# A change to a kernel

A Trainium2 kernel in raw Bass. Each change is traced through the code before it is run; then its result is given, and at the end why.

## The inputs

From the reference program:

~~~python
kernel_name = 'mk_pixart_seq_d1_seqx_r4_4d4d7d'
~~~

The reference program's inputs, by name, type and shape:

~~~text
x: float32 [4, 1024, 256]
cond_1024: float32 [4, 256]
ctx_768: float32 [4, 77, 192]
L0_xcond_ln1_w: float32 [256]
L0_xcond_ln1_b: float32 [256]
L0_xcond_g1_w: float32 [256, 256]
L0_xcond_g1_b: float32 [256]
L0_xcond_b1_w: float32 [256, 256]
L0_xcond_b1_b: float32 [256]
L0_xcond_ln2_w: float32 [256]
L0_xcond_ln2_b: float32 [256]
L0_xcond_g2_w: float32 [256, 256]
L0_xcond_g2_b: float32 [256]
L0_xcond_b2_w: float32 [256, 256]
L0_xcond_b2_b: float32 [256]
L0_xcond_sa_wq: float32 [256, 1024]
L0_xcond_sa_wkv: float32 [256, 2048]
L0_xcond_sa_wo: float32 [1024, 256]
L0_xcond_sa_bo: float32 [256]
L0_xcond_ca_lnc_w: float32 [192]
L0_xcond_ca_lnc_b: float32 [192]
L0_xcond_ca_wq: float32 [256, 1024]
L0_xcond_ca_wkv: float32 [192, 2048]
L0_xcond_ca_wo: float32 [1024, 256]
L0_xcond_ca_bo: float32 [256]
L0_xcond_ff_w1: float32 [256, 1024]
L0_xcond_ff_b1: float32 [1024]
L0_xcond_ff_w2: float32 [1024, 256]
L0_xcond_ff_b2: float32 [256]
~~~

## The kernel

This version passes the check below. Parts that the changes do not touch are left out, as marked.

~~~python
from contextlib import ExitStack
import numpy as np
import concourse.bass as bass
from concourse import mybir
F32 = mybir.dt.float32
F16 = mybir.dt.float16
ALU = mybir.AluOpType
ACT = mybir.ActivationFunctionType
AX_X = mybir.AxisListType.X
P = 128
B, N, D = 4, 1024, 256
M, DC = 77, 192
H, DH = 16, 64
MID = H * DH
HID = 4 * D
PAIRS = H // 2
TT = N // P
KD = D // P
KM = MID // P
HALF = N // 2
DH2 = 2 * DH
EPS = 1e-5
WS = 64.0
MS = 64.0
def clear_semaphores(nc, sems):
    nc.all_engine_barrier()
    nc.clear_and_free_semaphores(sems)
    nc.all_engine_barrier()
def prepare(nc, tag, consts, x_src, cond, norm, weights, xT_hi, xT_lo, context=None):
    lnw, lnb, gw, gb, bw, bb = norm
    with ExitStack() as ctx:
        def sb(name, shape, dt=F32):
            return ctx.enter_context(nc.sbuf_tensor(f"{tag}_{name}", shape, dt))
        sems = []
        ctx.callback(clear_semaphores, nc, sems)
        def sem(name):
            sems.append(nc.alloc_semaphore(f"{tag}_{name}"))
            return sems[-1]
# ... lines 39 to 56 left out
        ps_gate = ctx.enter_context(nc.psum_tensor(f"{tag}_gate", [P, 2, KD, B], F32))
        ps_t = [ctx.enter_context(nc.psum_tensor(f"{tag}_t{i}", [P, HALF], F32)) for i in range(4)]
# ... lines 59 to 61 left out
        s_x = [sem(f"s_x{b}") for b in range(B)]
# ... lines 63 to 73 left out
        VARIANCE, STEPS = 3, 8
        first_w = [0, 0] + [len(weights) * n // (B - 1) for n in range(1, B)]
        if context is not None:
# ... lines 77 to 84 left out
            ps_c = [ctx.enter_context(nc.psum_tensor(f"{tag}_c{k}", [P, HALF], F32)) for k in range(2)]
# ... lines 86 to 88 left out
        def _(sp):
            x_v = x_src.rearrange("b (t p) d -> b p t d", p=P)
            sp.dma_start(xs[:, 0], x_v[0]).then_inc(s_x[0], 16)
            sp.dma_start(ident[:], consts["identity"]).then_inc(s_ident, 16)
            for k in range(KD):
# ... lines 94 to 100 left out
            for b in range(1, B):
                sp.dma_start(xs[:, b], x_v[b]).then_inc(s_x[b], 16)
            if context is not None:
                sp.dma_start(cs[:], c_src.rearrange("b m d -> m b d")).then_inc(s_c, 16)
# ... lines 105 to 112 left out
        def _(pool):
            for b in range(B):
                for n in range(4):
                    k, h = n // 2, n % 2
                    pool.wait_ge(s_hi, 4 * b + n + 1)
                    pool.tensor_tensor(xT_lo[:, b, k, h * HALF:(h + 1) * HALF], xn[:, n, :],
                                       xT_hi[:, b, k, h * HALF:(h + 1) * HALF], ALU.subtract).then_inc(s_lo, 1)
        @block.scalar
        def _(act):
            def deviations(i):
                rows, tiles = (P, TT) if i < B else (M, B)
                at = (slice(0, rows), i, slice(0, tiles))
                act.wait_ge(s_stat, STEPS * i + VARIANCE)
                act.activation(root[at], var[at], ACT.Sqrt).then_inc(s_root, 1)
            def normalise(b):
                act.wait_ge(s_stat, STEPS * (b + 1))
                for t in range(TT):
                    ins = act.activation(xs[:, b, t, :], xs[:, b, t, :], ACT.Identity, bias=shift[:, b, t:t + 1],
                                         scale=rstd[:, b, t:t + 1])
                ins.then_inc(s_xc, 1)
# ... lines 133 to 183 left out
        def _(dve):
            def variances(i, source, tiles, rows):
                for t in range(tiles):
                    ins = dve.bn_stats(stats[0:rows, i, t, :], source[:, t, :])
                ins.then_inc(s_stat, 1)
                dve.wait_ge(s_stat, STEPS * i + 1)
                for t in range(tiles):
                    ins = dve.bn_aggr(mv[0:rows, i, t, :], stats[0:rows, i, t, :])
                ins.then_inc(s_stat, 1)
                dve.wait_ge(s_stat, STEPS * i + 2)
                dve.tensor_scalar(var[0:rows, i, 0:tiles], mv[0:rows, i, 0:tiles, 1], EPS, None,
                                  ALU.add).then_inc(s_stat, 1)
# ... lines 196 to 215 left out
                def wide(i, n):
                    return cols[:, i:i + n, :].rearrange("p i (k a) -> p (i k) a", a=1).broadcast_to([P, n * KD, B])
# ... lines 218 to 227 left out
            def context_norm():
                dve.wait_ge(s_c, 48)
                variances(B, cs, B, M)
                reciprocals(B, B, M)
                dve.wait_ge(s_stat, STEPS * (B + 1))
                for b in range(B):
                    ins = dve.tensor_scalar(cs[:, b, :], cs[:, b, :], mv[0:M, B, b, 0:1], rstd[0:M, B, b:b + 1],
                                            ALU.subtract, ALU.mult)
                ins.then_inc(s_cn, 1)
                for i, op in enumerate((ALU.mult, ALU.add)):
                    dve.wait_ge(s_cn, i + 1)
                    dve.tensor_tensor(cs[:], cs[:], crow[:, i:i + 1, :].broadcast_to([M, B, DC]), op).then_inc(s_cn, 1)
            def weights_low(b):
                for n in range(first_w[b], first_w[b + 1]):
                    src, w_hi, w_lo = weights[n]
                    rows = min(P, src.shape[0])
                    dve.wait_ge(s_whi, n + 1)
                    dve.scalar_tensor_tensor(out=w_lo[0:rows], in0=staged[0:rows, n, :], scalar=WS,
                                             in1=w_hi[0:rows], op0=ALU.mult, op1=ALU.subtract).then_inc(s_wlo, 1)
# ... lines 247 to 253 left out
            for b in range(2):
                dve.wait_ge(s_x[b], 16)
                variances(b, xs[:, b], TT, P)
                reciprocals(b, TT, P)
            tables()
            for b in range(B):
                if b + 2 < B:
                    dve.wait_ge(s_x[b + 2], 16)
                    variances(b + 2, xs[:, b + 2], TT, P)
                for n in range(4):
# ... lines 264 to 280 left out
def pair_at(j):
    if isinstance(j, int):
        return j // PAIRS % B, bass.ds(j % PAIRS * P, P)
    return (j >> 3) & (B - 1), bass.ds((j & (PAIRS - 1)) * P, P)
def split_product(pe, out, k_tiles, lhs, rhs, lhs_at, rhs_at, start=True, stop=True):
    terms = [(k, a, b) for k in k_tiles for a, b in ((0, 0), (1, 0), (0, 1))]
    for i, (k, a, b) in enumerate(terms):
        ins = pe.matmul(out, lhs[a][lhs_at(k)], rhs[b][rhs_at(k)], start=(start and i == 0),
                        stop=(stop and i == len(terms) - 1))
    return ins
def output_projection(pe, o_hi, o_lo, wo, ps_y, s_y, s_yr, b, s_ot, parts):
    o, last = (o_hi, o_lo), KM - 1
    def product(t, ks, start, stop):
        ts = slice(t * P, (t + 1) * P)
        return split_product(pe, ps_y[t % 4], ks, o, wo, lambda k: (slice(None), k, ts),
                             lambda k: (slice(None), k, slice(None)), start, stop)
# ... lines 297 to 301 left out
            pe.wait_ge(s_ot, 1 + parts * (KM * b + last) + 1)
        product(t, (last,), False, True).then_inc(s_y, 1)
    pe.wait_ge(s_ot, 1 + parts * KM * (b + 1))
    for t in range(4, TT):
        pe.wait_ge(s_yr, 1 + TT * b + t - 3)
        product(t, range(KM), True, True).then_inc(s_y, 1)
def self_attention(nc, consts, x_src, x_dst, bo, xT, wq, wk, wv, wo):
    NK = N // P
    MAXB = 4 * TT
    STEP_MAX = {1: range(0, 6), 2: range(6, 11), 3: range(11, 16), 4: range(16, 22), 5: range(22, 27),
                6: range(27, 32)}
    ident16, ropeC, ropeS, ones32 = consts["ident16"], consts["ropeC"], consts["ropeS"], consts["ones32"]
    with ExitStack() as ctx:
        def sb(name, shape, dt=F32):
            return ctx.enter_context(nc.sbuf_tensor(f"sa_{name}", shape, dt))
        def ps(name, shape):
            return ctx.enter_context(nc.psum_tensor(f"sa_{name}", shape, F32))
        def sem(name):
            return ctx.enter_context(nc.semaphore(f"sa_{name}"))
        q_hh = sb("q_hh", [P, 2, 2, N], F16)
# ... lines 322 to 327 left out
        lo = sb("lo", [P, 2, N], F16)
        v_pair = sb("v_pair", [P, 2, NK, P])
        probs = sb("probs", [P, 2, 2, N])
        acc = sb("acc", [P, 2, N])
# ... lines 332 to 335 left out
        xr = sb("xr", [P, TT, D])
# ... lines 337 to 346 left out
        s_x = sem("s_x")
        s_xb = sem("s_xb")
        s_swap = [sem("s_swapk"), sem("s_swapq")]
        s_stack = [sem("s_stackk"), sem("s_stackq")]
# ... lines 351 to 356 left out
        s_kq_r = sem("s_kq_r")
# ... lines 358 to 379 left out
        s_out = sem("s_out")
        block = ctx.enter_context(nc.Block())
        x_v = x_src.rearrange("b (t p) d -> b p t d", p=P)
        y_v = x_dst.rearrange("b (t p) d -> b p t d", p=P)
        @block.sync
        def _(sp):
            def swap(j):
                for i in range(2):
                    sp.wait_ge(s_kq_r, 4 * j + 2 * i + 2)
                    sp.dma_start(swp[0:P:2, i, :], raw[1:P:2, i, :]).then_inc(s_swap[i], 16)
                    sp.dma_start(swp[1:P:2, i, :], raw[0:P:2, i, :]).then_inc(s_swap[i], 16)
            def stack(j, par):
                for i in range(2):
                    sp.wait_ge(s_hi, 2 * j + i + 1)
                    for x in range(2):
                        mine = hi[DH * x:DH * x + DH, i, :]
                        first, second = ((k_hl[0:DH], k_h1[0:DH]), (q_hh[0:DH], q_hh[DH:P]))[i]
                        sp.dma_start(first[:, par, x, :], mine).then_inc(s_stack[i], 16)
                        sp.dma_start(second[:, par, x, :], mine).then_inc(s_stack[i], 16)
                    sp.wait_ge(s_lo, 2 * j + i + 1)
                    for x in range(2):
                        dst = (k_hl[DH:P], q_lm[0:DH])[i]
                        sp.dma_start(dst[:, par, x, :], lo[DH * x:DH * x + DH, i, :]).then_inc(s_stack[i], 16)
            sp.dma_start(bo_row[:, 0, :], bo.partition_broadcast(P)).then_inc(s_bo, 16)
            swap(0)
            sp.wait_ge(s_init, 4)
            stack(0, 0)
            swap(1)
            for b in range(B):
                if b >= 1:
                    sp.wait_ge(s_out, 16 * b)
                sp.dma_start(xr[:], x_v[b]).then_inc(s_x, 16)
                with sp.Fori(0, PAIRS // 2) as pp:
                    for par in range(2):
                        g = b * PAIRS + pp * 2 + par
                        sp.wait_ge(s_st, 1 + 2 * NK * g)
                        stack(g + 1, 1 - par)
                        swap(g + 2)
                sp.wait_ge(s_yr, 1 + TT * b + TT)
                sp.dma_start(y_v[b], xr[:]).then_inc(s_out, 16)
            sp.wait_ge(s_out, 16 * B)
            for i in range(2):
                sp.wait_ge(s_swap[i], 32 * (B * PAIRS + 2))
                sp.wait_ge(s_stack[i], 96 * (B * PAIRS + 1))
        @block.gpsimd
        def _(pool):
            def rotate(j, i, table):
                pool.wait_ge(s_swap[i], 32 * j + 32)
                if table == 0:
                    pool.tensor_tensor(raw[:, i, :], raw[:, i, :], ropeC[:, :], ALU.mult).then_inc(s_cos, 1)
                else:
                    pool.tensor_tensor(swp[:, i, :], swp[:, i, :], ropeS[:, :], ALU.mult).then_inc(s_sin, 1)
            def low(j, i):
                pool.wait_ge(s_hi, 2 * j + i + 1)
                pool.wait_ge(s_stack[i], 96 * j)
                pool.tensor_tensor(lo[:, i, :], raw[:, i, :], hi[:, i, :], ALU.subtract).then_inc(s_lo, 1)
            def add_probs(g, kt):
                pool.wait_ge(s_p, 1 + 2 * NK * g + 2 * kt + 1)
                if kt == 1:
                    before = probs[:, 0, 0, :]
                else:
                    before = acc[:, 0, :]
                    pool.wait_ge(s_acc0, (NK - 1) * g + kt - 1)
                pool.tensor_tensor(acc[:, 0, :], before, probs[:, kt % 2, 0, :], ALU.add).then_inc(s_acc0, 1)
            for i in range(2):
                rotate(1, i, 0)
                rotate(1, i, 1)
            for i in range(2):
                low(1, i)
            pool.wait_ge(s_bo, 16)
            with pool.Fori(0, B) as b:
                with pool.Fori(0, PAIRS) as p:
                    g = b * PAIRS + p
                    for kt in range(1, NK):
                        add_probs(g, kt)
                        if kt <= 4:
                            rotate(g + 2, (kt - 1) // 2, (kt - 1) % 2)
                        elif kt <= 6:
                            low(g + 2, kt - 5)
                pool.wait_ge(s_x, 16 * b + 16)
                pool.tensor_tensor(xr[:], xr[:], bo_row[:].broadcast_to([P, TT, D]), ALU.add).then_inc(s_xb, 1)
        @block.tensor
        def _(pe):
            def project(j, first):
                b, cols = pair_at(j)
                for i, w in enumerate((wk, wq)):
                    for c in range(2):
                        if i == 0:
                            for s, v in first(c):
                                pe.wait_ge(s, v)
                        else:
                            pe.wait_ge(s_kq_r, 4 * j + c + 1)
                        split_product(pe, ps_turn[c][:, :], range(KD), w, xT, lambda k: (slice(None), k, cols),
                                      lambda k, c=c: (slice(None), b, k, slice(c * HALF, (c + 1) * HALF)))\
                            .then_inc(s_kq_w, 1)
            def project_v(j):
                b, cols = pair_at(j)
                for c in range(2):
                    for q in range(4):
                        ks = slice((4 * c + q) * P, (4 * c + q + 1) * P)
                        ins = split_product(pe, ps_turn[c][:, q * P:(q + 1) * P], range(KD), xT, wv,
                                            lambda k, ks=ks: (slice(None), b, k, ks),
                                            lambda k: (slice(None), k, cols))
                    ins.then_inc(s_v_w, 1)
            def max_block(j, par, n):
                if n >= 2:
                    pe.wait_ge(s_max_r, MAXB * j + n - 1)
                x, t, c = n // (2 * TT), n // 2 % TT, n % 2
                pe.matmul(ps_turn[c][:, :], q_hh[:, par, x, t * P:(t + 1) * P],
                          k_hl[:, par, x, c * HALF:(c + 1) * HALF], start=True, stop=True).then_inc(s_max_w, 1)
            def max_rows(j, x):
                pe.wait_ge(s_z, 2 * j + x + 1)
                for c in range(2):
                    if x == 0:
                        pe.wait_ge(s_max_r, MAXB * (j + 1) - 1 + c)
                    else:
                        pe.wait_ge(s_row_r, 4 * j + c + 1)
                    for q in range(4):
                        ins = pe.matmul(ps_turn[c][0:DH + 1, q * P:(q + 1) * P], zcol[:, x, 4 * c + q, :],
                                        ident16[:, :], start=True, stop=True)
                    ins.then_inc(s_row_w, 1)
            def scores(par, x, kt, c):
                cs, ks = slice(c * HALF, (c + 1) * HALF), slice(kt * P, (kt + 1) * P)
                pe.matmul(ps_s[x][:, cs], k_hl[:, par, x, ks], q_hh[:, par, x, cs], start=True, stop=False)
                return pe.matmul(ps_s[x][:, cs], k_h1[:, par, x, ks], q_lm[:, par, x, cs], start=False, stop=True)
            def values(par, kt, c):
                cs = slice(c * HALF, (c + 1) * HALF)
                for x in range(2):
                    ins = pe.matmul(ps_o[DH * x:DH * x + DH, cs], v_pair[:, par, kt, DH * x:DH * x + DH],
                                    probs[:, kt % 2, x, cs], start=(kt == 0), stop=(kt == NK - 1))
                return ins
            project(0, lambda c: ())
            for c in range(2):
                pe.wait_ge(s_kq_r, 3 + c)
            project_v(0)
            project(1, lambda c: ((s_v_r, c + 1),))
            for i in range(2):
                pe.wait_ge(s_stack[i], 96)
            pe.wait_ge(s_kq_r, 8)
            for n in range(MAXB):
                max_block(0, 0, n)
            max_rows(0, 0)
            max_rows(0, 1)
            pe.sem_inc(s_st, 1)
            with pe.Fori(0, B) as b:
                with pe.Fori(0, PAIRS // 2) as pp:
                    for par in range(2):
                        g = b * PAIRS + pp * 2 + par
                        pe.wait_ge(s_yr, 1 + TT * b)
                        pe.wait_ge(s_row_r, 4 * (g + 1))
                        for kt in range(NK):
                            blocks = STEP_MAX.get(kt, ())
                            if kt == 1:
                                for i in range(2):
                                    pe.wait_ge(s_stack[i], 96 * (g + 2))
                                pe.wait_ge(s_kq_r, 4 * (g + 3))
                            for x in range(2):
                                if kt == 0:
                                    pe.wait_ge(s_p, 1 + 2 * NK * g)
                                else:
                                    pe.wait_ge(s_p, 1 + 2 * NK * g + 2 * (kt - 1) + x + 1)
                                for c in range(2):
                                    ins = scores(par, x, kt, c)
                                    if c == 1:
                                        ins.then_inc(s_st, 1)
                                    if 2 * x + c < len(blocks):
                                        max_block(g + 1, 1 - par, blocks[2 * x + c])
                            if kt == 0:
                                pe.wait_ge(s_sum_r, 1 + 2 * g)
                                project_v(g + 1)
                                project(g + 2, lambda c: ((s_v_r, 2 * (g + 1) + c + 1),))
                            else:
                                pe.wait_ge(s_p, 1 + 2 * NK * g + 2 * kt)
                                if kt == 1:
                                    pe.wait_ge(s_oev, 1 + g)
                                    pe.wait_ge(s_v_r, 2 * (g + 1))
                                for c in range(2):
                                    ins = values(par, kt - 1, c)
                                    if c == 1:
                                        ins.then_inc(s_pv, 1)
                                    if 4 + c < len(blocks):
                                        max_block(g + 1, 1 - par, blocks[4 + c])
                            if kt == 6:
                                max_rows(g + 1, 0)
                        max_rows(g + 1, 1)
                        pe.wait_ge(s_p, 1 + 2 * NK * (g + 1))
                        for c in range(2):
                            ins = values(par, NK - 1, c)
                        ins.then_inc(s_pv, 1)
                        pe.wait_ge(s_acc0, (NK - 1) * (g + 1))
                        pe.wait_ge(s_acc1, (NK - 1) * (g + 1))
                        for c in range(2):
                            pe.wait_ge(s_row_r, 4 * (g + 1) + 3 + c)
# ... lines 573 to 578 left out
        def _(act):
            def evacuate_kq(j, i, c):
                act.wait_ge(s_kq_w, 4 * j + 2 * i + c + 1)
                act.activation(raw[:, i, c * HALF:(c + 1) * HALF], ps_turn[c][:, :], ACT.Copy,
                               scale=1.0 / WS).then_inc(s_kq_r, 1)
            def evacuate_v(j, par):
                for c in range(2):
                    act.wait_ge(s_v_w, 2 * j + c + 1)
                    act.activation(v_pair[:, par, 4 * c:4 * c + 4, :],
                                   ps_turn[c].rearrange("p (a b) -> p a b", b=P), ACT.Copy,
                                   scale=1.0 / WS).then_inc(s_v_r, 1)
            def high(j, i):
                act.wait_ge(s_rot, 2 * j + i + 1)
                act.activation(hi[:, i, :], raw[:, i, :], ACT.Copy).then_inc(s_hi, 1)
            def row(j, par, x):
                for c in range(2):
                    act.wait_ge(s_row_w, 4 * j + 2 * x + c + 1)
                    act.activation(q_lm[DH:DH + 1, par, x, c * HALF:(c + 1) * HALF], ps_turn[c][DH:DH + 1, :],
                                   ACT.Copy).then_inc(s_row_r, 1)
            def exponentials(g, kt, x):
                act.wait_ge(s_st, 1 + 2 * NK * g + 2 * kt + x + 1)
                if kt >= 2:
                    act.wait_ge(s_pv, NK * g + kt - 1)
                    act.wait_ge((s_acc0, s_acc1)[x], (NK - 1) * g + max(1, kt - 2))
                act.activation(probs[:, kt % 2, x, :], ps_s[x][:, :], ACT.Exp, scale=float(DH) ** -0.5).then_inc(s_p, 1)
            act.sem_inc(s_p, 1)
# ... lines 605 to 616 left out
            act.wait_ge(s_init, 4)
            row(0, 0, 0)
            for i in range(2):
                act.wait_ge(s_stack[i], 96)
                high(1, i)
            row(0, 0, 1)
            with act.Fori(0, B) as b:
                with act.Fori(0, PAIRS // 2) as pp:
                    for par in range(2):
                        g = b * PAIRS + pp * 2 + par
                        p = pp * 2 + par
                        for kt in range(NK):
                            exponentials(g, kt, 0)
                            exponentials(g, kt, 1)
                            if kt == 0:
                                evacuate_v(g + 1, 1 - par)
                                for i in range(2):
                                    act.wait_ge(s_lo, 2 * (g + 1) + i + 1)
                                    for c in range(2):
                                        evacuate_kq(g + 2, i, c)
                            if kt in (3, 5):
                                i = (kt - 3) // 2
                                act.wait_ge(s_stack[i], 96 * (g + 2))
                                high(g + 2, i)
                            if kt == 6:
                                row(g + 1, 1 - par, 0)
                        row(g + 1, 1 - par, 1)
                        act.wait_ge(s_pv, NK * (g + 1))
                        act.wait_ge(s_ot, 1 + 2 * g)
                        act.activation(o_pair[:], ps_o[:], ACT.Copy).then_inc(s_oev, 1)
                        for c in range(2):
                            act.wait_ge(s_sum_w, 2 * g + c + 1)
                            act.activation(inv[:, c * HALF:(c + 1) * HALF], ps_turn[c][:, :], ACT.Copy).then_inc(s_sum_r, 1)
        @block.vector
        def _(dve):
            def rotated(j, i):
                dve.wait_ge(s_sin, 2 * j + i + 1)
                dve.wait_ge(s_cos, 2 * j + i + 1)
                dve.tensor_tensor(raw[:, i, :], raw[:, i, :], swp[:, i, :], ALU.add).then_inc(s_rot, 1)
            def maximum(j, n):
                x, t, c = n // (2 * TT), n // 2 % TT, n % 2
                dve.wait_ge(s_max_w, MAXB * j + n + 1)
                dve.reduce_max(mx[:, x, c, t:t + 1], ps_turn[c][:, :], AX_X).then_inc(s_max_r, 1)
                if n % (2 * TT) == 2 * TT - 1:
                    dve.wait_ge(s_max_r, MAXB * j + n + 1)
                    dve.tensor_tensor(mc[:, x, :], mx[:, x, 0, :], mx[:, x, 1, :], ALU.max).then_inc(s_mc, 1)
                    dve.wait_ge(s_mc, 2 * j + x + 1)
                    dve.tensor_scalar(zcol[:, x, :, DH], mc[:, x, :], -1.0 / MS, None, ALU.mult).then_inc(s_z, 1)
            def add_probs(g, kt):
                dve.wait_ge(s_p, 1 + 2 * NK * g + 2 * kt + 2)
                if kt == 1:
                    before = probs[:, 0, 1, :]
                else:
                    before = acc[:, 1, :]
                    dve.wait_ge(s_acc1, (NK - 1) * g + kt - 1)
                dve.tensor_tensor(acc[:, 1, :], before, probs[:, kt % 2, 1, :], ALU.add).then_inc(s_acc1, 1)
            dve.sem_inc(s_ot, 1)
# ... lines 674 to 679 left out
            for i in range(2):
                dve.wait_ge(s_swap[i], 32)
                dve.tensor_tensor(raw[:, i, :], raw[:, i, :], ropeC[:, :], ALU.mult).then_inc(s_cos, 1)
                dve.tensor_tensor(swp[:, i, :], swp[:, i, :], ropeS[:, :], ALU.mult).then_inc(s_sin, 1)
                rotated(0, i)
            for i in range(2):
                dve.wait_ge(s_hi, i + 1)
                dve.tensor_tensor(lo[:, i, :], raw[:, i, :], hi[:, i, :], ALU.subtract).then_inc(s_lo, 1)
            for n in range(MAXB // 2):
                maximum(0, n)
            rotated(1, 0)
            rotated(1, 1)
            for n in range(MAXB // 2, MAXB):
                maximum(0, n)
            with dve.Fori(0, B) as b:
                with dve.Fori(0, PAIRS) as p:
                    g = b * PAIRS + p
                    for kt in range(1, NK):
                        blocks = STEP_MAX.get(kt, ())
                        for n in blocks[:4]:
                            maximum(g + 1, n)
                        if kt >= 2:
                            add_probs(g, kt - 1)
                        for n in blocks[4:]:
                            maximum(g + 1, n)
                        if kt in (3, 5):
                            rotated(g + 2, (kt - 3) // 2)
                    add_probs(g, NK - 1)
                    for c in range(2):
                        n, cs = 2 * g + c + 1, slice(c * HALF, (c + 1) * HALF)
                        dve.wait_ge(s_sum_r, 1 + n)
                        dve.reciprocal(inv[:, cs], inv[:, cs]).then_inc(s_inv, 1)
                        dve.wait_ge(s_inv, n)
                        dve.wait_ge(s_oev, 1 + g + 1)
                        dve.tensor_tensor(o_pair[:, cs], o_pair[:, cs], inv[:, cs], ALU.mult).then_inc(s_div, 1)
                        dve.wait_ge(s_div, n)
# ... lines 716 to 719 left out
                for t in range(TT):
                    dve.wait_ge(s_y, TT * b + t + 1)
                    dve.scalar_tensor_tensor(out=xr[:, t, :], in0=ps_y[t % 4], scalar=1.0 / WS, in1=xr[:, t, :],
                                             op0=ALU.mult, op1=ALU.add).then_inc(s_yr, 1)
def project_context(nc, consts, cT, wk, wv, k_hh, k_lo, v_all):
    ropeC, ropeS = consts["ropeC"], consts["ropeS"]
    PH = PAIRS // 2
    with ExitStack() as ctx:
        def sb(name, shape, dt=F32):
            return ctx.enter_context(nc.sbuf_tensor(f"cv_{name}", shape, dt))
        sems = []
        ctx.callback(clear_semaphores, nc, sems)
        def sem(name):
            sems.append(nc.alloc_semaphore(f"cv_{name}"))
            return sems[-1]
# ... lines 735 to 739 left out
        banks = [ctx.enter_context(nc.psum_tensor(f"cv_bank{i}", [P, HALF], F32)) for i in range(8)]
# ... lines 741 to 750 left out
        s_stack = sem("s_stack")
        block = ctx.enter_context(nc.Block())
        def half(n):
            return slice(n * PH, (n + 1) * PH)
        @block.sync
        def _(sp):
# ... lines 757 to 760 left out
            for n in range(2):
                sp.wait_ge(s_hi, n + 1)
                for x in range(2):
                    for dst in (k_hh[0:DH], k_hh[DH:P]):
                        sp.dma_start(dst[:, half(n), x], hi[DH * x:DH * x + DH, half(n)]).then_inc(s_stack, 16)
                sp.wait_ge(s_lo, n + 1)
                for x in range(2):
                    sp.dma_start(k_lo[:, half(n), x], lo[DH * x:DH * x + DH, half(n)]).then_inc(s_stack, 16)
            sp.wait_ge(s_stack, 16 * 12)
        @block.tensor
        def _(pe):
            for pair in range(PAIRS):
                split_product(pe, banks[pair][:, 0:B * M].rearrange("p (b m) -> p b m", m=M), range(KD), wk, cT,
                              lambda k: (slice(None), k, slice(pair * P, (pair + 1) * P)),
                              lambda k: (slice(None), slice(None), k, slice(0, M))).then_inc(s_k_w, 1)
            for n in range(2 * B):
                b, cs = n // 2, slice(n % 2 * HALF, (n % 2 + 1) * HALF)
                pe.wait_ge(s_k_r, n + 1)
                split_product(pe, banks[n][0:M, :], range(KD), cT, wv, lambda k: (slice(None), b, k, slice(0, M)),
                              lambda k: (slice(None), k, cs)).then_inc(s_v_w, 1)
# ... lines 781 to 796 left out
            def rows(buffer, n):
                return buffer[:, half(n)].rearrange("p a b m -> p (a b) m")
            def table(rope):
                return rope[:, 0:M].rearrange("p (a m) -> p a m", a=1).broadcast_to([P, PH * B, M])
# ... lines 801 to 812 left out
def cross_attention(nc, consts, x_src, x_dst, bo, xT, k_hh, k_lo, v_all, wq, wo):
    ropeC, ropeS = consts["ropeC"], consts["ropeS"]
    with ExitStack() as ctx:
        def sb(name, shape, dt=F32):
            return ctx.enter_context(nc.sbuf_tensor(f"ca_{name}", shape, dt))
        def ps(name, shape):
            return ctx.enter_context(nc.psum_tensor(f"ca_{name}", shape, F32))
        def sem(name):
            return ctx.enter_context(nc.semaphore(f"ca_{name}"))
# ... lines 822 to 836 left out
        xr = sb("xr", [P, TT, D])
# ... lines 838 to 845 left out
        s_x = sem("s_x")
        s_xb = sem("s_xb")
        s_swap = [sem(f"s_swap{par}") for par in range(2)]
        s_stack = [sem(f"s_stack{par}") for par in range(2)]
# ... lines 850 to 872 left out
        s_out = sem("s_out")
        block = ctx.enter_context(nc.Block())
        x_v = x_src.rearrange("b (t p) d -> b p t d", p=P)
        y_v = x_dst.rearrange("b (t p) d -> b p t d", p=P)
        @block.sync
        def _(sp):
            def swap(j, par):
                sp.wait_ge(s_q_r, 2 * j + 2)
                sp.dma_start(swp[0:P:2, par, :], raw[1:P:2, par, :]).then_inc(s_swap[par], 16)
                sp.dma_start(swp[1:P:2, par, :], raw[0:P:2, par, :]).then_inc(s_swap[par], 16)
            def stack(j, par):
                sp.wait_ge(s_hi, j + 1)
                for x in range(2):
                    sp.dma_start(q_hl[0:DH, par, x, :], hi[DH * x:DH * x + DH, :]).then_inc(s_stack[par], 16)
                sp.wait_ge(s_lo, j + 1)
                for x in range(2):
                    sp.dma_start(q_hl[DH:P, par, x, :], lo[DH * x:DH * x + DH, :]).then_inc(s_stack[par], 16)
            sp.dma_start(bo_row[:, 0, :], bo.partition_broadcast(P)).then_inc(s_bo, 16)
            sp.dma_start(ident[:], consts["identity"]).then_inc(s_ident, 16)
            swap(0, 0)
            swap(1, 1)
            stack(0, 0)
            stack(1, 1)
            swap(2, 0)
            for b in range(B):
                if b >= 1:
                    sp.wait_ge(s_out, 16 * b)
                sp.dma_start(xr[:], x_v[b]).then_inc(s_x, 16)
                with sp.Fori(0, PAIRS // 2) as pp:
                    for par in range(2):
                        g = b * PAIRS + pp * 2 + par
                        stack(g + 2, par)
                        swap(g + 3, 1 - par)
                sp.wait_ge(s_yr, 1 + TT * b + TT)
                sp.dma_start(y_v[b], xr[:]).then_inc(s_out, 16)
            sp.wait_ge(s_out, 16 * B)
            for par in range(2):
                sp.wait_ge(s_swap[par], 32 * (B * PAIRS // 2 + 2 - par))
                sp.wait_ge(s_stack[par], 64 * (B * PAIRS // 2 + 1))
        @block.gpsimd
        def _(pool):
            def rotate(j, par, used=None):
                if used is not None:
                    pool.wait_ge(s_lo, used)
                pool.wait_ge(s_q_r, 2 * j + 2)
                pool.tensor_tensor(rot[:, par, :], raw[:, par, :], ropeC[:, :], ALU.mult).then_inc(s_cos, 1)
                pool.wait_ge(s_swap[par], 32 * (j >> 1) + 32)
                pool.tensor_tensor(swp[:, par, :], swp[:, par, :], ropeS[:, :], ALU.mult).then_inc(s_sin, 1)
            def normalise(j, par):
                pool.wait_ge(s_inv, 2 * j + 2)
                pool.tensor_tensor(e[:, par, 1], e[:, par, 1],
                                   inv[:, par, 1, :].rearrange("p (t a) -> p t a", a=1).broadcast_to([P, TT, M]),
                                   ALU.mult).then_inc(s_prob1, 1)
            def pick_values(j, par):
                b, cols = pair_at(j)
                pool.tensor_copy(v_pair[:, par, :], v_all[:, b, cols]).then_inc(s_v, 1)
# ... lines 929 to 933 left out
            with pool.Fori(0, B) as b:
                with pool.Fori(0, PAIRS // 2) as pp:
                    for par in range(2):
# ... lines 937 to 940 left out
                        rotate(g + 3, 1 - par, g + 2)
                pool.wait_ge(s_x, 16 * b + 16)
                pool.tensor_tensor(xr[:], xr[:], bo_row[:].broadcast_to([P, TT, D]), ALU.add).then_inc(s_xb, 1)
        @block.tensor
        def _(pe):
            def project(j, c):
                b, cols = pair_at(j)
                split_product(pe, ps_turn[c][:, :], range(KD), wq, xT, lambda k: (slice(None), k, cols),
                              lambda k: (slice(None), b, k, slice(c * HALF, (c + 1) * HALF))).then_inc(s_q_w, 1)
            def scores(j, par, x):
                b, pair = (j >> 3) & (B - 1), j & (PAIRS - 1)
                for t in range(TT):
                    ts = slice(t * P, (t + 1) * P)
                    pe.matmul(ps_sc[:, t, 0:M], q_hl[:, par, x, ts], k_hh[:, pair, x, b, :], start=True, stop=False)
                    ins = pe.matmul(ps_sc[:, t, 0:M], q_hl[0:DH, par, x, ts], k_lo[:, pair, x, b, :],
                                    start=False, stop=True)
                ins.then_inc(s_sc_w, 1)
            def transposes(par, x):
                for t in range(TT):
                    ins = pe.transpose(ps_pt[0:M, t * P:(t + 1) * P], e[:, par, x, t, :], ident[:, :])
                ins.then_inc(s_pt_w, 1)
            for j in range(3):
                for c in range(2):
                    if j >= 1:
                        pe.wait_ge(s_q_r, 2 * (j - 1) + c + 1)
                    project(j, c)
            pe.wait_ge(s_stack[0], 64)
            scores(0, 0, 0)
            pe.wait_ge(s_sc_r, 1)
# ... lines 970 to 972 left out
            def values(g, par):
                pe.wait_ge(s_v, g + 1)
                pe.wait_ge(s_ot, 1 + g)
                pe.wait_ge(s_pt_r, 1 + 2 * g + 2)
                for c in range(2):
                    for x in range(2):
                        cs = slice(c * HALF, (c + 1) * HALF)
                        ins = pe.matmul(ps_o[DH * x:DH * x + DH, cs], v_pair[:, par, DH * x:DH * x + DH],
                                        pT[:, x, cs], start=True, stop=True)
                ins.then_inc(s_pv, 1)
            def iteration(b, p, par, first=False):
                g = b * PAIRS + p
                pe.wait_ge(s_stack[1 - par], 64 * (((g + 1) >> 1) + 1))
                pe.wait_ge(s_sc_r, 2 * (g + 1))
                scores(g + 1, 1 - par, 0)
# ... lines 988 to 1011 left out
        def _(act):
            def evacuate(j, par, c):
                act.wait_ge(s_q_w, 2 * j + c + 1)
                act.activation(raw[:, par, c * HALF:(c + 1) * HALF], ps_turn[c][:, :], ACT.Copy,
                               scale=1.0 / WS).then_inc(s_q_r, 1)
            def high(j, par):
                act.wait_ge(s_rot, j + 1)
                act.activation(hi[:], rot[:, par, :], ACT.Copy).then_inc(s_hi, 1)
            def exponentials(j, par, x):
                act.wait_ge(s_sc_r, 2 * j + x + 1)
                act.activation(e[:, par, x], e[:, par, x], ACT.Exp, scale=float(DH) ** -0.5).then_inc(s_e, 1)
            def untranspose(g, x):
                act.wait_ge(s_pt_w, 2 * g + x + 1)
                act.activation(pT[:, x, :], ps_pt[0:M, :], ACT.Copy).then_inc(s_pt_r, 1)
# ... lines 1026 to 1031 left out
            for c in range(2):
                evacuate(2, 0, c)
            act.wait_ge(s_stack[0], 64)
            high(1, 1)
            exponentials(0, 0, 0)
            exponentials(0, 0, 1)
            def split_output(g, p):
                act.wait_ge(s_pv, 1 + g + 1)
                act.activation(o_hi[:, p, :], ps_o[:], ACT.Copy).then_inc(s_ohi, 1)
            def iteration(g, p, par, first=False):
                if not first:
                    split_output(g - 1, p - 1)
                act.wait_ge(s_stack[1 - par], 64 * (((g + 1) >> 1) + 1))
                high(g + 2, par)
                act.wait_ge(s_pv, 1 + g)
# ... lines 1047 to 1061 left out
        def _(dve):
            def rotated(j, par):
                dve.wait_ge(s_sin, j + 1)
                dve.wait_ge(s_cos, j + 1)
                dve.tensor_tensor(rot[:, par, :], rot[:, par, :], swp[:, par, :], ALU.add).then_inc(s_rot, 1)
            def low(j, par):
                dve.wait_ge(s_hi, j + 1)
                dve.tensor_tensor(lo[:], rot[:, par, :], hi[:], ALU.subtract).then_inc(s_lo, 1)
            def shift(j, par, x):
                dve.wait_ge(s_sc_w, 2 * j + x + 1)
                dve.reduce_max(mx[:, x, :], ps_sc[:, :, 0:M], AX_X).then_inc(s_mx, 1)
                dve.wait_ge(s_mx, 2 * j + x + 1)
                dve.tensor_tensor(e[:, par, x], ps_sc[:, :, 0:M],
                                  mx[:, x, :].rearrange("p (t a) -> p t a", a=1).broadcast_to([P, TT, M]),
                                  ALU.subtract).then_inc(s_sc_r, 1)
            def totals(j, par, x):
                dve.wait_ge(s_e, 2 * j + x + 1)
                dve.reduce_sum(total[:, x, :], e[:, par, x], AX_X).then_inc(s_total, 1)
                dve.wait_ge(s_total, 2 * j + x + 1)
                dve.reciprocal(inv[:, par, x, :], total[:, x, :]).then_inc(s_inv, 1)
                if x == 0:
                    dve.wait_ge(s_inv, 2 * j + 1)
                    dve.tensor_tensor(e[:, par, 0], e[:, par, 0],
                                      inv[:, par, 0, :].rearrange("p (t a) -> p t a", a=1).broadcast_to([P, TT, M]),
                                      ALU.mult).then_inc(s_prob0, 1)
            dve.sem_inc(s_ot, 1)
            dve.sem_inc(s_yr, 1)
            for j in range(2):
                rotated(j, j)
                if j == 1:
                    dve.wait_ge(s_stack[0], 64)
                low(j, j)
            shift(0, 0, 0)
            shift(0, 0, 1)
            totals(0, 0, 0)
            def split_output(g, p):
                dve.wait_ge(s_ohi, g + 1)
                dve.tensor_tensor(o_lo[:, p, :], ps_o[:], o_hi[:, p, :], ALU.subtract).then_inc(s_ot, 1)
            def iteration(g, p, par, first=False):
                shift(g + 1, 1 - par, 0)
                rotated(g + 2, par)
                totals(g, par, 1)
                if not first:
                    split_output(g - 1, p - 1)
                dve.wait_ge(s_stack[1 - par], 64 * (((g + 1) >> 1) + 1))
                low(g + 2, par)
                shift(g + 1, 1 - par, 1)
                totals(g + 1, 1 - par, 0)
# ... lines 1110 to 1121 left out
def feed_forward(nc, tag, x_src, x_dst, b1, b2, xT, w1, w2):
    with ExitStack() as ctx:
        def sb(name, shape, dt=F32):
            return ctx.enter_context(nc.sbuf_tensor(f"{tag}_{name}", shape, dt))
        def sem(name):
            return ctx.enter_context(nc.semaphore(f"{tag}_{name}"))
# ... lines 1128 to 1130 left out
        xr = sb("xr", [P, 2, TT, D])
        b1_col = sb("b1_col", [P, KM])
        b2_row = sb("b2_row", [P, 1, D])
        ps_h = [ctx.enter_context(nc.psum_tensor(f"{tag}_ps_h{i}", [P, N], F32)) for i in range(2)]
        ps_y = [ctx.enter_context(nc.psum_tensor(f"{tag}_ps_y{i}", [P, HALF], F32)) for i in range(4)]
        s_b = sem("s_b")
        s_x = [sem("s_x0"), sem("s_x1")]
# ... lines 1138 to 1144 left out
        s_out = sem("s_out")
        block = ctx.enter_context(nc.Block())
        x_v = x_src.rearrange("b (t p) d -> b p t d", p=P)
        y_v = x_dst.rearrange("b (t p) d -> b p t d", p=P)
        @block.sync
        def _(sp):
            sp.dma_start(b1_col[:], b1.rearrange("(k p) -> p k", p=P),
                         allow_slow_non_contiguous=True).then_inc(s_b, 16)
            sp.dma_start(b2_row[:, 0, :], b2.partition_broadcast(P)).then_inc(s_b, 16)
            sp.dma_start(xr[:, 0], x_v[0]).then_inc(s_x[0], 16)
            for b in range(B):
                if b + 1 < B:
                    if b >= 1:
                        sp.wait_ge(s_out, 16 * b)
                    sp.dma_start(xr[:, 1 - b % 2], x_v[b + 1]).then_inc(s_x[1 - b % 2], 16)
                sp.wait_ge(s_yr, 1 + TT * b + TT)
                sp.dma_start(y_v[b], xr[:, b % 2]).then_inc(s_out, 16)
            sp.wait_ge(s_out, 16 * B)
        @block.tensor
        def _(pe):
# ... lines 1165 to 1179 left out
        def _(act):
            act.sem_inc(s_g, 1)
            act.wait_ge(s_b, 32)
            with act.Fori(0, B) as b:
                for m in range(KM):
                    act.wait_ge(s_h, KM * b + m + 1)
                    if m >= 2:
                        act.wait_ge(s_lo, 1 + KM * b + m - 1)
                    act.activation(hid[:, m % 2, :], ps_h[m % 2][:, :], ACT.Gelu, bias=b1_col[:, m:m + 1],
                                   scale=1.0 / WS).then_inc(s_g, 1)
        @block.vector
        def _(dve):
# ... lines 1192 to 1194 left out
            with dve.Fori(0, B // 2) as bb:
                for par in range(2):
                    b = bb * 2 + par
                    dve.wait_ge(s_x[par], 16 * bb + 16)
                    dve.tensor_tensor(xr[:, par], xr[:, par], b2_row[:].broadcast_to([P, TT, D]),
                                      ALU.add).then_inc(s_xb, 1)
# ... lines 1201 to 1208 left out
                    for t in range(TT):
                        dve.wait_ge(s_y, TT * b + t + 1)
                        dve.scalar_tensor_tensor(out=xr[:, par, t, :], in0=ps_y[t % 4][:, 0:D], scalar=1.0 / WS,
                                                 in1=xr[:, par, t, :], op0=ALU.mult, op1=ALU.add).then_inc(s_yr, 1)
def load_constants(nc, consts, cosines, sines):
    with ExitStack() as ctx:
        ident = ctx.enter_context(nc.sbuf_tensor("const_ident", [P, P], F32))
        s_load = ctx.enter_context(nc.semaphore("const_load"))
        s_made = ctx.enter_context(nc.semaphore("const_made"))
        block = ctx.enter_context(nc.Block())
        @block.sync
        def _(sp):
            sp.dma_start(ident[:], consts["identity"]).then_inc(s_load, 16)
            sp.dma_start(consts["ropeC"][:], cosines).then_inc(s_load, 16)
            sp.dma_start(consts["ropeS"][:], sines).then_inc(s_load, 16)
            sp.wait_ge(s_load, 48)
        @block.vector
        def _(dve):
            dve.memset(consts["ones32"][:], 1.0).then_inc(s_made, 1)
            dve.wait_ge(s_load, 48)
            dve.tensor_copy(consts["ident16"][:], ident[:]).then_inc(s_made, 1)
def program(nc, a, identity, cosines, sines, out):
    with ExitStack() as top:
        def keep(name, shape, dt=F32):
            return top.enter_context(nc.sbuf_tensor(name, shape, dt))
        consts = {"identity": identity, "ident16": keep("ident16", [P, P], F16),
                  "ropeC": keep("ropeC", [P, N]), "ropeS": keep("ropeS", [P, N]), "ones32": keep("ones32", [P, DH])}
        x1 = nc.dram_tensor("x_after_self", (B, N, D), F32, kind="Internal").ap()
        x2 = nc.dram_tensor("x_after_cross", (B, N, D), F32, kind="Internal").ap()
        xT = (keep("xT_hi", [P, B, KD, N], F16), keep("xT_lo", [P, B, KD, N], F16))
        load_constants(nc, consts, cosines, sines)
        def units(src, pair, width):
            hi, lo = pair
            rows = src.shape[0]
            if width == N:
                return [(src[k * P:min(rows, (k + 1) * P), :], hi[:, k, :], lo[:, k, :]) for k in range(-(-rows // P))]
            n = N // width
            return [(src[k * P:(k + n) * P, :].rearrange("(k p) n -> p k n", p=P),
                     hi[:, k:k + n, :].rearrange("p k n -> p (k n)"), lo[:, k:k + n, :].rearrange("p k n -> p (k n)"))
                    for k in range(0, rows // P, n)]
        def split_pair(ctx, name, k, width):
            return tuple(ctx.enter_context(nc.sbuf_tensor(f"{name}_{part}", [P, k, width], F16)) for part in ("hi", "lo"))
        norm1 = [a[n] for n in ("ln1_w", "ln1_b", "g1_w", "g1_b", "b1_w", "b1_b")]
        norm2 = [a[n] for n in ("ln2_w", "ln2_b", "g2_w", "g2_b", "b2_w", "b2_b")]
        for tag, src in (("sa", a["x"]), ("ca", x1)):
            with ExitStack() as ctx:
# ... lines 1255 to 1262 left out
                else:
                    cT = tuple(ctx.enter_context(nc.sbuf_tensor(f"cT_{part}", [P, B, KD, M], F16))
# ... lines 1265 to 1267 left out
                    k_hh, k_lo = (ctx.enter_context(nc.sbuf_tensor(n, [rows, PAIRS, 2, B, M], F16))
                                  for n, rows in (("k_hh", P), ("k_lo", DH)))
                    v_all = ctx.enter_context(nc.sbuf_tensor("v_all", [M, B, MID], F32))
# ... lines 1271 to 1278 left out
def rope_tables():
    inv = (np.float32(1.0) / np.float32(10000.0) ** (np.arange(0, DH, 2, dtype=np.float32) / np.float32(DH)))
    ang = inv.astype(np.float32)[:, None] * np.arange(N, dtype=np.float32)[None, :]
    rows = np.arange(P) % DH // 2
    sign = np.where(np.arange(P) % 2 == 0, -1.0, 1.0).astype(np.float32)[:, None]
    return np.cos(ang)[rows].astype(np.float32), (np.sin(ang)[rows] * sign).astype(np.float32)
def kernel(**inputs):
# ... lines 1286 to 1291 left out
    aps = {name: nc.dram_tensor(f"in_{name}", v.shape, mybir.dt.from_np(v.dtype), kind="ExternalInput").ap()
           for name, v in arrays.items()}
    out = nc.dram_tensor("out_x", (B, N, D), F32, kind="ExternalOutput").ap()
# ... lines 1295 to 1299 left out
~~~

## The check

Each version is built for the chip and then run in the instruction-level simulator with its race detector on. The run must end, and the outputs must be finite and agree with the reference within bounds. A version can fail by a data race, a semaphore race, a deadlock, NaN or inf, wrong values, a read of memory that it has not written, or a refusal by the build. The simulator fills memory that was never written with NaN and refuses most reads of bytes that still belong to an earlier tile.

## Change 1, to the kernel above

~~~diff
--- before.py
+++ after.py
@@ -308,8 +308,8 @@
 def self_attention(nc, consts, x_src, x_dst, bo, xT, wq, wk, wv, wo):
     NK = N // P
     MAXB = 4 * TT
-    STEP_MAX = {1: range(0, 6), 2: range(6, 11), 3: range(11, 16), 4: range(16, 22), 5: range(22, 27),
-                6: range(27, 32)}
+    STEP_MAX = {1: range(0, 6), 2: range(6, 11), 3: range(11, 15), 4: range(15, 20), 5: range(20, 25),
+                6: range(25, 30), 7: range(30, 32)}
     ident16, ropeC, ropeS, ones32 = consts["ident16"], consts["ropeC"], consts["ropeS"], consts["ones32"]
     with ExitStack() as ctx:
         def sb(name, shape, dt=F32):
@@ -406,15 +406,15 @@
             stack(0, 0)
             swap(1)
             for b in range(B):
-                if b >= 1:
-                    sp.wait_ge(s_out, 16 * b)
-                sp.dma_start(xr[:], x_v[b]).then_inc(s_x, 16)
                 with sp.Fori(0, PAIRS // 2) as pp:
                     for par in range(2):
                         g = b * PAIRS + pp * 2 + par
                         sp.wait_ge(s_st, 1 + 2 * NK * g)
                         stack(g + 1, 1 - par)
                         swap(g + 2)
+                if b >= 1:
+                    sp.wait_ge(s_out, 16 * b)
+                sp.dma_start(xr[:], x_v[b]).then_inc(s_x, 16)
                 sp.wait_ge(s_yr, 1 + TT * b + TT)
                 sp.dma_start(y_v[b], xr[:]).then_inc(s_out, 16)
             sp.wait_ge(s_out, 16 * B)
@@ -454,8 +454,10 @@
                         add_probs(g, kt)
                         if kt <= 4:
                             rotate(g + 2, (kt - 1) // 2, (kt - 1) % 2)
-                        elif kt <= 6:
-                            low(g + 2, kt - 5)
+                        elif kt == 5:
+                            low(g + 2, 0)
+                        elif kt == 7:
+                            low(g + 2, 1)
                 pool.wait_ge(s_x, 16 * b + 16)
                 pool.tensor_tensor(xr[:], xr[:], bo_row[:].broadcast_to([P, TT, D]), ALU.add).then_inc(s_xb, 1)
         @block.tensor
@@ -529,10 +531,6 @@
                         pe.wait_ge(s_row_r, 4 * (g + 1))
                         for kt in range(NK):
                             blocks = STEP_MAX.get(kt, ())
-                            if kt == 1:
-                                for i in range(2):
-                                    pe.wait_ge(s_stack[i], 96 * (g + 2))
-                                pe.wait_ge(s_kq_r, 4 * (g + 3))
                             for x in range(2):
                                 if kt == 0:
                                     pe.wait_ge(s_p, 1 + 2 * NK * g)
@@ -542,6 +540,10 @@
                                     ins = scores(par, x, kt, c)
                                     if c == 1:
                                         ins.then_inc(s_st, 1)
+                                    if kt == 1 and x == 0 and c == 0:
+                                        for i in range(2):
+                                            pe.wait_ge(s_stack[i], 96 * (g + 2))
+                                        pe.wait_ge(s_kq_r, 4 * (g + 3))
                                     if 2 * x + c < len(blocks):
                                         max_block(g + 1, 1 - par, blocks[2 * x + c])
                             if kt == 0:
@@ -634,13 +636,14 @@
                                     act.wait_ge(s_lo, 2 * (g + 1) + i + 1)
                                     for c in range(2):
                                         evacuate_kq(g + 2, i, c)
-                            if kt in (3, 5):
-                                i = (kt - 3) // 2
-                                act.wait_ge(s_stack[i], 96 * (g + 2))
-                                high(g + 2, i)
+                            if kt == 3:
+                                act.wait_ge(s_stack[0], 96 * (g + 2))
+                                high(g + 2, 0)
                             if kt == 6:
                                 row(g + 1, 1 - par, 0)
                         row(g + 1, 1 - par, 1)
+                        act.wait_ge(s_stack[1], 96 * (g + 2))
+                        high(g + 2, 1)
                         act.wait_ge(s_pv, NK * (g + 1))
                         act.wait_ge(s_ot, 1 + 2 * g)
                         act.activation(o_pair[:], ps_o[:], ACT.Copy).then_inc(s_oev, 1)
@@ -702,8 +705,8 @@
                             add_probs(g, kt - 1)
                         for n in blocks[4:]:
                             maximum(g + 1, n)
-                        if kt in (3, 5):
-                            rotated(g + 2, (kt - 3) // 2)
+                        if kt in (3, 7):
+                            rotated(g + 2, (kt - 3) // 4)
                     add_probs(g, NK - 1)
                     for c in range(2):
                         n, cs = 2 * g + c + 1, slice(c * HALF, (c + 1) * HALF)
@@ -895,14 +898,14 @@
             stack(1, 1)
             swap(2, 0)
             for b in range(B):
-                if b >= 1:
-                    sp.wait_ge(s_out, 16 * b)
-                sp.dma_start(xr[:], x_v[b]).then_inc(s_x, 16)
                 with sp.Fori(0, PAIRS // 2) as pp:
                     for par in range(2):
                         g = b * PAIRS + pp * 2 + par
                         stack(g + 2, par)
                         swap(g + 3, 1 - par)
+                if b >= 1:
+                    sp.wait_ge(s_out, 16 * b)
+                sp.dma_start(xr[:], x_v[b]).then_inc(s_x, 16)
                 sp.wait_ge(s_yr, 1 + TT * b + TT)
                 sp.dma_start(y_v[b], xr[:]).then_inc(s_out, 16)
             sp.wait_ge(s_out, 16 * B)
~~~

### Trace

1. The diff, hunk by hunk.
 - `STEP_MAX`: steps 3 to 6 get other ranges and a step 7 appears. Touches `ps_turn`, `s_max_w`, `s_max_r`, on PE and DVE.
 - Self-attention sync: the `xr` load (`s_out`, `s_x`) moves below the pair loop.
 - Pool: `low(g + 2, 1)` moves from kt 6 to kt 7 (`lo`, `raw`, `hi`, `s_lo`).
 - PE: the `s_stack` and `s_kq_r` waits move behind the first `scores` of kt 1.
 - ACT: `high(g + 2, 1)` moves from kt 5 to behind `row(g + 1, 1 - par, 1)` (`hi`, `s_hi`).
 - DVE: `rotated(g + 2, 1)` moves from kt 5 to kt 7 (`raw`, `swp`, `s_rot`).
 - Cross-attention sync: the same `xr` move.

2. `STEP_MAX` coverage. The ranges are 0..5, 6..10, 11..14, 15..19, 20..24, 25..29, 30..31, with counts 6+5+4+5+5+5+2 = 32 = `MAXB`. No block is lost or repeated. PE issues at most 4 + 2 per step (indices `2 * x + c` and `4 + c`), so six fits. DVE takes `blocks[:4]` then `blocks[4:]`, in the same numeric order.

3. Does anything on PE assume that all 32 blocks are out by the end of kt 6? In PE's loop, unchanged, stands `if kt == 6: max_rows(g + 1, 0)`. For x = 0 it runs `pe.wait_ge(s_z, 2 * j + x + 1)` and then, per c, `pe.wait_ge(s_max_r, MAXB * (j + 1) - 1 + c)`. With g = 0, j = 1: `s_z` must reach 3, then `s_max_r` must reach 63 for c = 0 and 64 for c = 1.

4. Values at that point for g = 0. The prologue runs `maximum(0, n)` for n = 0..31, each `then_inc(s_max_r, 1)`, so `s_max_r` = 32. Through kt 6 PE has issued `max_block(1, 1, n)` for n = 0..29, so `s_max_w` = 62 at most. DVE's `maximum(1, n)` waits `s_max_w` >= 32 + n + 1, so n = 0..29 can finish and `s_max_r` reaches 62. The `s_z` wait is met: n = 15 (kt 4) triggers the x = 0 `s_z` increment, giving 3. The `s_max_r` wait for 63 is not met.

5. Can anything else raise `s_max_r` to 63? The only printed increment is the `reduce_max` in `maximum`. Block 30 needs `s_max_w` >= 63, and that increment belongs to `max_block(1, 1, 30)`, which PE now issues at kt 7, behind the blocked wait on PE's own queue. DVE at kt 7 therefore stops at `maximum(1, 30)`. Lines 674 to 679 of DVE are left out; a preset of `s_max_r` there would disagree with `max_block`, whose wait `MAXB * j + n - 1` is exactly the count that block n - 2, the previous user of the same bank, has been read. With no bias, 63 cannot come. PE waits for DVE and DVE waits for PE.

6. Before the change, step 6 ended with block 31, so 64 was reachable when `max_rows` waited. The wait is needed because `max_rows` writes into the same `ps_turn` banks. Its constant now asks for blocks that come later in PE's program.

7. Is the blocked point reached at all? PE at g = 0 kt 1 needs `s_stack[i]` >= 192 and `s_kq_r` >= 12. `stack(1, 1)` on sync needs `s_hi` 3, 4 and `s_lo` 3, 4: prologue `high(1, i)` on ACT and prologue `low(1, i)` on Pool supply them. `swap(2)` follows it. ACT's `evacuate_kq(2, i, c)` at kt 0 waits `s_lo` 3, 4, then raises `s_kq_r` to 12. Nothing there rests on a later step, so PE proceeds to kt 6.

8. Moved waits on PE. Scores at kt 1, x = 0, c = 0 read the `par` halves of `k_hl`, `q_hh`, `k_h1`, `q_lm`, covered by the previous trip's stack waits or the prologue's 96, and, for the row of `q_lm` that ACT's `row` writes, by PE's unchanged `s_row_r` wait for 4 * (g + 1). The first `max_block` comes after the moved waits, so `ps_turn` is evacuated (`s_kq_r` 12) before block 0 writes it. `values(par, 0, c)` has its own `s_oev` and `s_v_r` waits. Closed.

9. `high(g + 2, 1)`, `low` and `rotated`. `rotated(2, 1)` at DVE kt 7 needs `s_sin`, `s_cos` >= 6, from Pool kt 3 and 4. ACT then waits `s_stack[1]` >= 192 and `s_rot` >= 6; the previous low reader of `hi[:, 1, :]` is ordered by ACT's earlier `s_lo` wait. Pool's `low(2, 1)` waits `s_hi` >= 6, behind `add_probs(0, 7)`, which PE needs first. In the next trip ACT at kt 0 waits `s_lo` >= 6 before overwriting `raw`. Counts stay in order (i = 0 then 1) on every engine, and `s_stack[1]` gains 6 DMAs times 16 = 96 per pair. These moves would introduce no cycle of their own.

10. `xr` loads. Pool's add waits `s_x` >= 16b + 16 after its pair loop; sync's loop does not wait on that add. The load for b >= 1 still follows `s_out` >= 16b, so the store of `xr` has landed. The Trainium skill states for DMA engines that only the full 16 means all data landed, and here no two stores of `xr` are in flight together on `s_out`. Cross-attention uses the same waits; part of its `iteration` is left out and is not guessed at.

11. Weighing. The moved norms, stacks and `xr` loads trace clean. The one fault is the redistribution of `STEP_MAX` against the unchanged `max_rows(g + 1, 0)` at kt 6: a wait for 63 with at most 62 attainable, on the first pair and on every schedule. The forecast is a stop in self-attention, before any output is stored.

Verdict before the run: it deadlocks (chance of passing: 2 in 100).

### Result

The version deadlocked.

~~~text
DeadlockException: Deadlock detected!
simulate(): machine quiescent with 23 timeline(s) still parked — deadlock:
  core 0 I-1073: parked on SemWait { wait: SyncWait { sync_type: semaphore, id: 128, ant_name: Some("sa_s_p"), wait_mode: sem_ge_reg, wait_value: None, wait_reg: Some("Pool_tmp_1069") }, receive_overhead_ns: 8 }
  core 0 I-1877: parked on SemWait { wait: SyncWait { sync_type: semaphore, id: 120, ant_name: Some("sa_s_max_r"), wait_mode: sem_ge_reg, wait_value: None, wait_reg: Some("PE_tmp_1874") }, receive_overhead_ns: 29 }
  core 0 I-2984: parked on SemWait { wait: SyncWait { sync_type: semaphore, id: 123, ant_name: Some("sa_s_row_w"), wait_mode: sem_ge_reg, wait_value: None, wait_reg: Some("Activation_tmp_2981") }, receive_overhead_ns: 8 }
[cut]
~~~

## Trying a fix

Steps 3 to 5 found this. I-1877, PE on `sa_s_max_r`, is the wait for 63 in `max_rows(g + 1, 0)`; I-2984 is ACT's `row` on `sa_s_row_w`, starved behind it, and I-1073 is Pool on `sa_s_p`. Moving the call to kt 7 keeps the new ranges.

~~~diff
--- before.py
+++ after.py
@@ -562,5 +562,5 @@
                                     if 4 + c < len(blocks):
                                         max_block(g + 1, 1 - par, blocks[4 + c])
-                            if kt == 6:
+                            if kt == 7:
                                 max_rows(g + 1, 0)
                         max_rows(g + 1, 1)
~~~

Blocks 30 and 31 are issued before the call, so 63 and 64 become reachable. ACT's `row` still stands at kt 6 and now waits for PE's kt 7, but PE's scores and `values(par, 6, c)` there need only exponentials already issued, so no cycle forms. Bank order rests on the same counts. The main risk is a second fault in the moved `high`, `low`, `rotated` or `xr` lines, partly beside left-out code; their traced waits look sound. Chance of passing: 87 in 100.

The patched version passed the check.

The run confirms the cure: with PE's call at kt 7 the cycle is gone and no second fault shows; the patched version was not run on a chip. The new ranges stay. ACT's `row(g + 1, 1 - par, 0)`, left at kt 6, now holds back `exponentials(g, 7, x)` until that call, so their overlap with PE's kt 7 work is given up. `row` could also move behind them. The moved lines were not tested singly.

## Why change 1 failed

The rule comes from the code: a wait must not count an increment that only a later instruction of the waiting queue can cause. Before the change, the last range of `STEP_MAX` ended at the same step as the call, and PE issued its blocks ahead of it. A chip would hang too; the Trainium skill's page on debugging hangs names unsatisfiable semaphore waits as a usual cause.

The trace in hindsight. The forecast was right, by the real cause. Steps 3 to 5 decided it, and their numbers recount correctly. Step 11 has false words, "The moved norms, stacks": the change moves no norm and no `stack` call, but `high`, `low`, `rotated`, the `s_stack` and `s_kq_r` waits and the `xr` loads. Step 5 had to infer that the left-out DVE lines preset nothing on `s_max_r`; the parked PE wait bears that out in part, since a preset of 2 or more would have cleared it. The pass of the patched version settles the doubts of steps 8 to 10 for the simulator, since the moved waits, `high`, `low`, `rotated` and loads remain there.

To carry over. When numbered work is spread over later steps of a software pipeline, recount every wait on its count that stands on the issuing engine's own queue, and check that every item the wait counts is issued before that wait.
